# Macaron block kernel: splitting the slot-scatter and shared-store completion semaphores per staging buffer, with recomputed wait counts on every engine

A Trainium2 kernel in raw Bass, reviewed for correctness before it was run.

## The reference

~~~python
import numpy as np
import jax
import jax.numpy as jnp
def _softmax(x, axis=-1):
    return jax.nn.softmax(x, axis=axis)
def _gelu(x):
    return jax.nn.gelu(x, approximate=True)
def _silu(x):
    return jax.nn.silu(x)
def _sigmoid(x):
    return jax.nn.sigmoid(x)
def _layernorm(x, axis=-1, eps=1e-05):
    m = jnp.mean(x, axis=axis, keepdims=True)
    v = jnp.var(x, axis=axis, keepdims=True)
    return (x - m) / jnp.sqrt(v + eps)
def _scatter_add(tgt, idx, src, axis=0):
    return tgt.at[idx].add(src)
def _segment_sum(src, seg, n):
    return jax.ops.segment_sum(src, seg, n)
kernel_name = 'mk_macaron_d1_jaxref_r8_ca2da3'
def setup_inputs(seed: int=0):
    np.random.seed(seed)
    _w = jnp.asarray
    def _L0_attn_setup():
        import jax, jax.numpy as jnp
        import numpy as np
        HEADS = 16
        def _split_heads(t, h):
            b, y, hd = t.shape
            d = hd // h
            return t.reshape(b, y, h, d).transpose(0, 2, 1, 3).reshape(b * h, y, d)
        def _merge_heads(t, b, h):
            bh, y, d = t.shape
            return t.reshape(b, h, y, d).transpose(0, 2, 1, 3).reshape(b, y, h * d)
        key = jax.random.key(seed)
        ks = jax.random.split(key, 5)
        B, S, D = (8, 512, 128)
        scale = 1.0 / np.sqrt(D)
        x = jax.random.normal(ks[0], (B, S, D), dtype=jnp.float32)
        Wq = jax.random.normal(ks[1], (D, D), dtype=jnp.float32) * scale
        Wk = jax.random.normal(ks[2], (D, D), dtype=jnp.float32) * scale
        Wv = jax.random.normal(ks[3], (D, D), dtype=jnp.float32) * scale
        Wo = jax.random.normal(ks[4], (D, D), dtype=jnp.float32) * scale
        return {'x': x, 'Wq': Wq, 'Wk': Wk, 'Wv': Wv, 'Wo': Wo}
    _L0_attn_in = _L0_attn_setup()
    def _L0_ffn_setup():
        import jax, jax.numpy as jnp
        import numpy as np
        B, S, DIM = (4, 256, 128)
        E, K, HID = (8, 2, 512)
        key = jax.random.key(seed)
        ks = jax.random.split(key, 8)
        init = lambda k, sh: jax.random.normal(k, sh, jnp.float32) * 0.02
        return {'x': jax.random.normal(ks[0], (B, S, DIM), jnp.float32), 'gate_w': init(ks[1], (DIM, E)), 'gate_b': jnp.zeros((E,), jnp.float32), 'w1': init(ks[2], (E, DIM, HID)), 'b1': jnp.zeros((E, HID), jnp.float32), 'w2': init(ks[3], (E, HID, DIM)), 'b2': jnp.zeros((E, DIM), jnp.float32), 'ws1': init(ks[4], (DIM, HID)), 'bs1': jnp.zeros((HID,), jnp.float32), 'ws2': init(ks[5], (HID, DIM)), 'bs2': jnp.zeros((DIM,), jnp.float32)}
    _L0_ffn_in = _L0_ffn_setup()
    _d = {'L0_attn_x': _L0_attn_in['x'], 'L0_attn_Wq': _L0_attn_in['Wq'], 'L0_attn_Wk': _L0_attn_in['Wk'], 'L0_attn_Wv': _L0_attn_in['Wv'], 'L0_attn_Wo': _L0_attn_in['Wo'], 'L0_ffn_gate_w': _L0_ffn_in['gate_w'], 'L0_ffn_gate_b': _L0_ffn_in['gate_b'], 'L0_ffn_w1': _L0_ffn_in['w1'], 'L0_ffn_b1': _L0_ffn_in['b1'], 'L0_ffn_w2': _L0_ffn_in['w2'], 'L0_ffn_b2': _L0_ffn_in['b2'], 'L0_ffn_ws1': _L0_ffn_in['ws1'], 'L0_ffn_bs1': _L0_ffn_in['bs1'], 'L0_ffn_ws2': _L0_ffn_in['ws2'], 'L0_ffn_bs2': _L0_ffn_in['bs2']}
    _x0 = _d['L0_attn_x']
    _d['L0_attn_x'] = jax.random.normal(jax.random.fold_in(jax.random.key(seed), 1), (32, 256, 128), dtype=_x0.dtype)
    del _x0
    return _d
def reference(L0_attn_x, L0_attn_Wq, L0_attn_Wk, L0_attn_Wv, L0_attn_Wo, L0_ffn_gate_w, L0_ffn_gate_b, L0_ffn_w1, L0_ffn_b1, L0_ffn_w2, L0_ffn_b2, L0_ffn_ws1, L0_ffn_bs1, L0_ffn_ws2, L0_ffn_bs2):
    def _L0_attn_ref(x, Wq, Wk, Wv, Wo):
        import jax, jax.numpy as jnp
        import numpy as np
        HEADS = 16
        def _split_heads(t, h):
            b, y, hd = t.shape
            d = hd // h
            return t.reshape(b, y, h, d).transpose(0, 2, 1, 3).reshape(b * h, y, d)
        def _merge_heads(t, b, h):
            bh, y, d = t.shape
            return t.reshape(b, h, y, d).transpose(0, 2, 1, 3).reshape(b, y, h * d)
        b = x.shape[0]
        h = HEADS
        q = _split_heads(x @ Wq.T, h)
        k = _split_heads(x @ Wk.T, h)
        v = _split_heads(x @ Wv.T, h)
        d = q.shape[-1]
        z = jnp.einsum('byq,byk->bkq', q, k) / jnp.sqrt(jnp.asarray(d, x.dtype))
        z = jax.nn.softmax(z, axis=-1)
        z = jnp.einsum('byz,bvy->bvz', z, v)
        z = _merge_heads(z, b, h)
        return z @ Wo.T
    def _L0_ffn_ref(x, gate_w, gate_b, w1, b1, w2, b2, ws1, bs1, ws2, bs2):
        import jax, jax.numpy as jnp
        import numpy as np
        B, S, DIM = (4, 256, 128)
        E, K, HID = (8, 2, 512)
        orig_shape = x.shape
        xf = x.reshape(-1, DIM)
        logits = xf @ gate_w + gate_b
        top_w, top_i = jax.lax.top_k(logits, K)
        gw = jax.nn.softmax(top_w, axis=-1).astype(xf.dtype)
        combine = (gw[:, :, None] * jax.nn.one_hot(top_i, E, dtype=xf.dtype)).sum(axis=1)
        out = jnp.zeros_like(xf)
        for e in range(E):
            h = jax.nn.gelu(xf @ w1[e] + b1[e], approximate=False)
            out = out + combine[:, e:e + 1] * (h @ w2[e] + b2[e])
        shared = jax.nn.gelu(xf @ ws1 + bs1, approximate=False) @ ws2 + bs2
        return (out + shared).reshape(orig_shape)
    x = L0_attn_x
    x = x + 0.5 * _L0_ffn_ref(_layernorm(x, axis=-1), L0_ffn_gate_w, L0_ffn_gate_b, L0_ffn_w1, L0_ffn_b1, L0_ffn_w2, L0_ffn_b2, L0_ffn_ws1, L0_ffn_bs1, L0_ffn_ws2, L0_ffn_bs2)
    x = x + _L0_attn_ref(_layernorm(x, axis=-1), L0_attn_Wq, L0_attn_Wk, L0_attn_Wv, L0_attn_Wo)
    x = x + 0.5 * _L0_ffn_ref(_layernorm(x, axis=-1), L0_ffn_gate_w, L0_ffn_gate_b, L0_ffn_w1, L0_ffn_b1, L0_ffn_w2, L0_ffn_b2, L0_ffn_ws1, L0_ffn_bs1, L0_ffn_ws2, L0_ffn_bs2)
    return x
_drawn_inputs = setup_inputs
def setup_inputs(seed=0):
    import zlib
    import numpy as np
    out = dict(_drawn_inputs(seed))
    spreads = {'L0_ffn_gate_b': (0.0, 0.1),
     'L0_ffn_b1': (0.0, 0.416),
     'L0_ffn_b2': (0.0, 0.1),
     'L0_ffn_bs1': (0.0, 0.317),
     'L0_ffn_bs2': (0.0, 0.1)}
    factors = {}
    for name, (base, spread) in spreads.items():
        noise = np.random.default_rng([zlib.crc32(name.encode()), seed]).standard_normal(out[name].shape)
        drawn = base * np.exp(spread * noise) if base else spread * noise
        out[name] = jnp.asarray(drawn.astype(out[name].dtype))
    for name, factor in factors.items():
        out[name] = (out[name] * factor).astype(out[name].dtype)
    return out
~~~

## The kernel before

This version failed with a semaphore race:

~~~text
SemaphoreRace: Activation (I-7425) waits for semaphore $145 scattered >= 272, which can be met by Pool (I-1657) (incremented it to 16), Pool (I-1670) (incremented it to 32), Pool (I-1673) (incremented it to 48), Pool (I-1676) (incremented it to 64), Pool (I-1679) (incremented it to 80), Pool (I-1682) (incremented it to 96), Pool (I-1685) (incremented it to 112), Pool (I-1688) (incremented it to 128), Pool (I-1691) (incremented it to 144), Pool (I-1694) (incremented it to 160), Pool (I-1697) (incremented it to 176), Pool (I-1700) (incremented it to 192), Pool (I-1703) (incremented it to 208), Pool (I-1706) (incremented it to 224), Pool (I-1709) (incremented it to 240), Pool (I-1712) (incremented it to 256), Pool (I-1715) (incremented it to 272) and also by Pool (I-1712) (incremented it to 256), Pool (I-1715) (incremented it to 272), Pool (I-1725) (incremented it to 288), Pool (I-1728) (incremented it to 304), Pool (I-1731) (incremented it to 320), Pool (I-1734) (incremented it to 336), Pool (I-1737) (incremented it to 352), Pool (I-1740) (incremented it to 368), Pool (I-1743) (incremented it to 384), Pool (I-1746) (incremented it to 400), Pool (I-1749) (incremented it to 416), Pool (I-1752) (incremented it to 432), Pool (I-1755) (incremented it to 448), Pool (I-1758) (incremented  [cut]
~~~

Parts that the change does not touch are left out, as marked.

~~~python
from contextlib import ExitStack
import numpy as np
import concourse.bass as bass
from concourse import mybir
F32 = mybir.dt.float32
BF16 = mybir.dt.bfloat16
I32 = mybir.dt.int32
ALU = mybir.AluOpType
ACT = mybir.ActivationFunctionType
AX = mybir.AxisListType
P = 128
HEAD = 8
EPS = 1e-5
BIG = 3.0e38
TILES = 8
HALF = TILES // 2
SEQS = TILES // 2
CHUNK = TILES * P
BT = 4
BLOCK = BT * P
STEPS = 8
RING = 4
AHEAD = 6
FREE = 12
HBANK = [0, 1, 2, 0, 1, 2, 0, 1, 2, 0, 1, 2, 0, 1, 2, 1]
def back(pattern, at):
    n = len(pattern)
    return next(d for d in range(1, n + 1) if pattern[(at - d) % n] == pattern[at % n])
def macaron_block(nc, x, wq, wk, wv, wo, gate_w, gate_b, w1, b1, w2, b2, ws1, bs1, ws2, bs2, out):
    batch, seq, dim = x.shape
    experts, _, hidden = w1.shape
    HC = hidden // P
    NX = experts + 1
    SH = experts
# ... lines 35 to 39 left out
    SHARED = gtok // BLOCK
    ROUTED = (2 * gtok - experts) // BLOCK + experts
    NB = per_group * STEPS
    RT = NB - SHARED
    assert RT >= ROUTED and dim == P and seq == 2 * P and HC == 4
    assert SHARED == STEPS
    CAP = gtok + BLOCK
    DUMMY = experts * CAP
    SROW = DUMMY + BLOCK
    NR = SROW + gtok
    NE = 4 * NB + 8
    K2 = 2 * TILES
    E_BASE = float(np.exp(1.0))
    EXP_BASE = float(np.exp(1.0 / np.sqrt(HEAD)))
    with ExitStack() as ctx:
        def sb(name, shape, dt=F32):
            return ctx.enter_context(nc.sbuf_tensor(name, shape, dt))
        def sem(name):
            return ctx.enter_context(nc.semaphore(name))
        def psum(name, shape, dt=F32):
            return ctx.enter_context(nc.psum_tensor(name, shape, dt))
        xbuf = nc.dram_tensor("slots_in", [4 * NR, 2 * P], BF16, kind="Internal").ap()
        ybuf = [nc.dram_tensor(f"slots_out{g}", [NB * BLOCK, P], F32, kind="Internal").ap() for g in range(groups)]
        X = sb("X", [P, chunks * TILES, P])
# ... lines 64 to 89 left out
        nidx = sb("nidx", [1, RT])
        zero = sb("zero", [P, BT, 2 * P], BF16)
        xin = sb("xin", [P, RING, BT, 2 * P], BF16)
        xT = sb("xT", [P, RING, 2, BLOCK], BF16)
        g32 = sb("g32", [P, 2, HC, BLOCK])
        gh = sb("gh", [P, 2, HC, BLOCK], BF16)
        gl = sb("gl", [P, 2, HC, BLOCK], BF16)
        yT = sb("yT", [P, 2, BLOCK])
        yout = sb("yout", [P, RING, BT, P])
        etab = sb("etab", [1, NE], I32)
        rtab = sb("rtab", [1, NE], I32)
# ... lines 101 to 105 left out
        xnT = sb("xnT", [P, CHUNK])
        xhl = sb("xhl", [P, 2, TILES, 2 * P], BF16)
        lg = sb("lg", [P, TILES, experts])
        lg2 = sb("lg2", [P, TILES, experts])
# ... lines 110 to 121 left out
        pick = sb("pick", [P, 2, TILES, experts])
        idx = sb("idx", [P, 2, K2], I32)
        pos = sb("pos", [P, per_group, K2])
        posge = sb("posge", [P, per_group * K2, experts])
        shift = sb("shift", [P, per_group * K2])
        hop = sb("hop", [P, experts])
        gix = sb("gix", [P, chunks, K2], I32)
        gidx = sb("gidx", [P, 2, K2], I32)
        wts = sb("wts", [P, 2, chunks * TILES])
        yg = sb("yg", [P, 2, K2, P])
        ysh = sb("ysh", [P, TILES, P])
        gram = sb("gram", [P, SEQS, P])
# ... lines 134 to 148 left out
        cnt_i = sb("cnt_i", [P, experts], I32)
        nb_i = sb("nb_i", [P, experts], I32)
        nb = sb("nb", [P, experts])
        cumm = sb("cumm", [1, experts, experts])
        cum = sb("cum", [1, experts])
        le = sb("le", [1, RT, experts])
        le2 = sb("le2", [1, RT, experts])
        en = sb("en", [1, RT])
        cp = sb("cp", [1, RT])
        bi = sb("bi", [1, RT])
        ok = sb("ok", [1, RT])
        bo = sb("bo", [1, RT])
        ro = sb("ro", [1, RT])
        hps = [psum(f"hps{i}", [P, BLOCK]) for i in range(3)]
        ytps = psum("ytps", [P, BLOCK])
        yps = psum("yps", [P, BT, P])
        tps = psum("tps", [P, 2, BT, P], BF16)
        c0 = psum("c0", [P, HALF, P])
        c1 = psum("c1", [P, SEQS, P])
        xload = [sem(f"xload{i}") for i in range(groups)]
        wload = [sem(f"wload{i}") for i in range(2)]
        w_hi, w_lo = sem("w_hi"), sem("w_lo")
        aload = sem("aload")
        const_ready, pool_order = sem("const_ready"), sem("pool_order")
        wT_ready, wT_sb = sem("wT_ready"), sem("wT_sb")
        zero_ready = sem("zero_ready")
        block_in = [sem(f"block_in{i}") for i in range(RING)]
        turned, xT_ready = sem("turned"), sem("xT_ready")
        up_done, gelu_done = sem("up_done"), sem("gelu_done")
        hi0_done, hi1_done, lo_done = sem("hi0_done"), sem("hi1_done"), sem("lo_done")
        down_done, yT_ready, y_turned, y_ready = sem("down_done"), sem("yT_ready"), sem("y_turned"), sem("y_ready")
        y_stored = [sem(f"y_stored{i}") for i in range(RING)]
        dve_order = sem("dve_order")
        var_ready, rstd_ready, xn_ready = sem("var_ready"), sem("rstd_ready"), sem("xn_ready")
        xn_turned, xnT_ready = sem("xn_turned"), sem("xnT_ready")
        split_hi, split_lo = sem("split_hi"), sem("split_lo")
        gate_done, assign_ready, rank_done = sem("gate_done"), sem("assign_ready"), sem("rank_done")
        dlog_ready, edl_ready, idx_ready = sem("dlog_ready"), sem("edl_ready"), sem("idx_ready")
        scattered, shared_stored = sem("scattered"), sem("shared_stored")
        sums_ready, count_done, table_ready, padded = sem("sums_ready"), sem("count_done"), sem("table_ready"), sem("padded")
        gidx_ready, gathered = sem("gidx_ready"), [sem(f"gathered{i}") for i in range(2)]
        shared_back, combined = sem("shared_back"), sem("combined")
        gram_done, gram_sb, a_done, a_sb = sem("gram_done"), sem("gram_sb"), sem("a_done"), sem("a_sb")
        scores_done, hd_ready, exp_ready, prob_ready = sem("scores_done"), sem("hd_ready"), sem("exp_ready"), sem("prob_ready")
        ct_done, ct_sb, weff_done, weff_sb = sem("ct_done"), sem("ct_sb"), sem("weff_done"), sem("weff_sb")
        att_done, att_added = sem("att_done"), sem("att_added")
        stored, passed = sem("stored"), sem("passed")
        x_v = x.rearrange("(c b) (p j) d -> c p b j d", b=SEQS, j=2)
        def norm_count(L, s, which):
            if L < 2:
                return s + L * per_group
            return s * 2 + (2 * per_group + (L - 2) * 2 * per_group + which)
        def chunk_of(L, s):
            return s + (L % groups) * per_group
        def parity(L, s):
            return (s + 1) % 2 if L == 0 else 0
        def wait_apart(eng, sem, value):
            eng.wait_ge(sem, value)
            eng.sem_inc(passed, 1)
        def look_up(eng, table, n, most):
            return nc.values_load(table[0:1, bass.ds(n, 1)], engines=[eng.engine], min_val=0, max_val=most,
                                  skip_runtime_bounds_check_because="the table is built from counts that bound its values")
        def buffer_free(eng, sem, per_stage, L, s):
            if L == 0 and s < 2:
                return
            before = s - 1 if L == 0 else s + L * per_group
            eng.wait_ge(sem, before * per_stage + 16)
        block = ctx.enter_context(nc.Block())
        @block.sync
        def _(sp):
            for t in range(RING):
                sp.sem_inc(y_stored[t], 16)
            sp.sem_inc(shared_stored, 16)
            def load_x(c):
                sp.dma_start(X[:, c * TILES:(c + 1) * TILES, :].rearrange("p (b j) d -> p b j d", b=SEQS),
                             x_v[c]).then_inc(xload[c // per_group], 16)
            def load_expert(n):
                e = SH if n == 0 else n - 1
                if n >= 2:
                    sp.wait_ge(w_lo, 2 * (n - 1))
                sp.dma_start(wst[:, n % 2, 0, :], ws1 if e == SH else w1[e]).then_inc(wload[n % 2], 16)
                sp.dma_start(wst[:, n % 2, 1, :].rearrange("p (j d) -> p j d", j=HC),
                             (ws2 if e == SH else w2[e]).rearrange("(j p) d -> p j d", p=P)).then_inc(wload[n % 2], 16)
            def store_shared(L, s):
                wait_apart(sp, split_lo, s + (L * per_group + 1))
                row = s * CHUNK + ((L * NR) + SROW)
                sp.dma_start(xbuf[bass.ds(row, CHUNK), :].rearrange("(p t) d -> p t d", t=TILES),
                             xhl[:, parity(L, s), :, :]).then_inc(shared_stored, 16)
            def load_block(n, slot):
                if not isinstance(n, int) or n >= RING:
                    wait_apart(sp, turned, n + (FREE - RING + 1))
                row = look_up(sp, rtab, n, 4 * NR - BLOCK)
                sp.dma_start(xin[:, slot, :, :], xbuf[bass.ds(row, BLOCK), :].rearrange("(p j) d -> p j d", j=BT))\
                    .then_inc(block_in[slot], 16)
            def store_block(L, s, u):
                n = s * STEPS + ((L - 1) * NB + u)
                wait_apart(sp, y_ready, n + (1 + FREE))
                row = s * (STEPS * BLOCK) + u * BLOCK
                sp.dma_start(ybuf[(L - 1) % groups][bass.ds(row, BLOCK), :].rearrange("(p j) d -> p j d", j=BT),
                             yout[:, u % RING, :, :]).then_inc(y_stored[u % RING], 16)
            def pad_slots(L):
                sp.wait_ge(table_ready, L + 1)
                for e in range(experts):
                    row = look_up(sp, padrow, e, 4 * NR - BLOCK)
                    sp.dma_start(xbuf[bass.ds(row, BLOCK), :].rearrange("(p j) d -> p j d", j=BT), zero[:, :, :])\
                        .then_inc(padded, 16)
            def fetch_shared(L, s):
                wait_apart(sp, combined, s + ((L - 2) * per_group + FREE))
                sp.dma_start(ysh[:, :, :], ybuf[L % groups][bass.ds(s * CHUNK, CHUNK), :].rearrange("(p t) d -> p t d", t=TILES))\
                    .then_inc(shared_back, 16)
            def store_chunk(L, s):
                c = chunk_of(L, s)
                wait_apart(sp, combined, s + ((L - 2) * per_group + FREE + 1))
                for b in range(SEQS):
                    src = X[:, bass.ds(c * TILES + 2 * b, 2), :]
                    dst = out[bass.ds(c * SEQS + b, 1)].rearrange("a (p j) d -> (a p) j d", j=2)
                    sp.dma_start(dst, src).then_inc(stored, 16)
            for c in range(per_group):
                load_x(c)
                if c == 0:
                    for n, w in enumerate((wq, wk, wv, wo)):
                        sp.dma_start(watt[:, n, :], w).then_inc(aload, 16)
                    sp.dma_start(gw[:, :], gate_w).then_inc(aload, 16)
                    sp.dma_start(gb[:, :], gate_b.rearrange("(a e) -> a e", a=1).to_broadcast([P, experts])).then_inc(aload, 16)
                    sp.dma_start(b1row[0:experts * HC, :], b1.rearrange("e (j p) -> (e j) p", p=P)).then_inc(aload, 16)
                    sp.dma_start(b1row[experts * HC:NX * HC, :], bs1.rearrange("(j p) -> j p", p=P)).then_inc(aload, 16)
                    sp.dma_start(b2row[0:experts, :], b2).then_inc(aload, 16)
                    sp.dma_start(b2row[experts:NX, :], bs2.rearrange("(a d) -> a d", a=1)).then_inc(aload, 16)
            load_expert(0)
            load_expert(1)
            for c in range(per_group, chunks):
                load_x(c)
            sp.wait_ge(const_ready, 1)
            for g in range(1, 4):
                sp.dma_start(xbuf[g * NR + DUMMY:g * NR + DUMMY + BLOCK, :].rearrange("(p j) d -> p j d", j=BT),
                             zero[:, :, :]).then_inc(zero_ready, 16)
            for s in range(per_group):
                store_shared(0, s)
                load_expert(2 * s + 2) if 2 * s + 2 < NX else None
                load_expert(2 * s + 3) if 2 * s + 3 < NX else None
            sp.wait_ge(zero_ready, 48)
            sp.wait_ge(scattered, 16)
            sp.wait_ge(shared_stored, 16 * (per_group + 1))
            sp.wait_ge(const_ready, 2)
            sp.sem_inc(turned, FREE)
            for n in range(AHEAD):
                load_block(n, n % RING)
            for L in range(1, 6):
                if L < 5:
                    pad_slots(L - 1)
                    sp.wait_ge(padded, 16 * experts * L)
                if L >= 2:
                    for t in range(RING):
                        sp.wait_ge(y_stored[t], 16 * (NB // RING * (L - 1) + 1))
                with sp.Fori(0, per_group) as s:
                    if L < 4:
                        wait_apart(sp, shared_stored, s * 16 + (16 * (per_group * L + 1)))
                    if L >= 2:
                        fetch_shared(L, s)
                    if L < 5:
                        for u in range(STEPS):
                            n = s * STEPS + ((L - 1) * NB + u)
                            if u + AHEAD == STEPS:
                                if L < 4:
                                    wait_apart(sp, scattered, s * (16 * K2) + (16 * K2 * per_group * L + 16))
                                else:
                                    sp.wait_ge(scattered, 16 * K2 * per_group * 4 + 16)
                            load_block(n + AHEAD, (u + AHEAD) % RING)
                            store_block(L, s, u)
                    if L < 4:
                        store_shared(L, s)
                    if L >= 4:
                        store_chunk(L, s)
            sp.wait_ge(stored, 16 * SEQS * chunks)
            for t in range(RING):
                sp.wait_ge(y_stored[t], 16 * (NB // RING * 4 + 1))
            for t in range(RING):
                sp.wait_ge(block_in[t], 16 * (NB // RING * 4 + 1 + (t < AHEAD - RING)))
        @block.gpsimd
        def _(pool):
            pool.memset(zero[:, :, :], 0.0).then_inc(const_ready, 1)
            order = [0]
            def put(inst):
                order[0] += 1
                inst.then_inc(pool_order, 1)
            put(pool.memset(mhalf[:, :], -0.5))
            put(pool.memset(ebase[:, :], E_BASE))
            put(pool.memset(idf[:, :], 0.0))
            put(pool.memset(idb[:, :], 0.0))
            put(pool.memset(etab[:, :], SH))
            put(pool.memset(onesb[:, :], 1.0))
            put(pool.memset(upper[:, :], 0.0))
            put(pool.memset(mask[:, :], 1.0))
            put(pool.memset(tri[:, :, :], 1.0))
            put(pool.memset(expbase[:, :], EXP_BASE))
            put(pool.memset(asum[:, :], 0.0))
            put(pool.memset(rtab[:, :], DUMMY))
            put(pool.iota(rev[:, :], [[-1, experts]], base=experts, channel_multiplier=0, allow_small_or_imprecise_dtypes=True))
            put(pool.iota(ecap[:, :], [[CAP, experts]], base=0, channel_multiplier=0, allow_small_or_imprecise_dtypes=True))
            put(pool.iota(nidx[:, :], [[1, RT]], base=0, channel_multiplier=0, allow_small_or_imprecise_dtypes=True))
            pool.wait_ge(pool_order, order[0])
            for g in range(4):
                put(pool.iota(rtab[:, g * NB:g * NB + SHARED], [[BLOCK, SHARED]], base=g * NR + SROW, channel_multiplier=0))
            for m in (idf, idb):
                put(pool.affine_select(out=m[:, :], in_=m[:, :], compare_op=ALU.not_equal, fill=1.0, base=0,
                                       pattern=[[-1, P]], channel_multiplier=1))
            put(pool.affine_select(out=upper[:, :], in_=upper[:, :], compare_op=ALU.is_ge, fill=1.0, base=0,
                                   pattern=[[-1, P]], channel_multiplier=1))
            put(pool.affine_select(out=tri[:, :, :], in_=tri[:, :, :], compare_op=ALU.is_ge, fill=0.0, base=0,
                                   pattern=[[1, experts], [-1, experts]], channel_multiplier=0))
            mk = mask[:, :].rearrange("p (k i) -> p k i", i=HEAD)
            put(pool.affine_select(out=mk, in_=mk, compare_op=ALU.is_ge, fill=0.0, base=0,
                                   pattern=[[-HEAD, P // HEAD], [0, HEAD]], channel_multiplier=1))
            pool.wait_ge(pool_order, order[0])
            pool.affine_select(out=mk, in_=mk, compare_op=ALU.is_ge, fill=0.0, base=HEAD - 1,
                               pattern=[[HEAD, P // HEAD], [0, HEAD]], channel_multiplier=-1).then_inc(const_ready, 1)
            pool.dma_start(xbuf[DUMMY:DUMMY + BLOCK, :].rearrange("(p j) d -> p j d", j=BT), zero[:, :, :]).then_inc(scattered, 16)
            pool.sem_inc(combined, FREE)
            def root(n):
                pool.wait_ge(var_ready, n + 1)
                pool.tensor_tensor(rstd[:, :], ve[:, :], mhalf[:, :], ALU.pow).then_inc(rstd_ready, 1)
            def gate_exp(r):
                pool.wait_ge(dlog_ready, r + 1)
                pool.tensor_tensor(edl[:, :], ebase[:, :], dlog[:, :], ALU.pow).then_inc(edl_ready, 1)
            def head_exp(t):
                pool.wait_ge(hd_ready, t + 1)
                pool.tensor_tensor(hex_[:, :, :], expbase[:, :].rearrange("p (b i) -> p b i", b=SEQS), hd2[:, :, :], ALU.pow)\
                    .then_inc(exp_ready, 1)
            def scatter(r, par):
                pool.wait_ge(split_lo, r + 1)
                wait_apart(pool, idx_ready, r + 1)
                for a in range(K2):
                    pool.indirect_dma_start(xbuf[:, :], bass.IndirectOffsetOnAxis(idx[:, par, a:a + 1], 0),
                                            xhl[:, par, a % TILES, :], None).then_inc(scattered, 16)
            def gather(L, s, par=0):
                k = s + (L - 2) * per_group
                c = chunk_of(L, s)
                pool.wait_ge(combined, k + (FREE - (1 if L == 5 and s > 0 else 0)))
                pool.wait_ge(table_ready, L - 1)
                pool.tensor_copy(gidx[:, par, :], gix[:, bass.ds(c, 1), :].rearrange("p a k -> p (a k)")).then_inc(gidx_ready, 1)
                wait_apart(pool, gidx_ready, k + 1)
                for a in range(K2):
                    pool.indirect_dma_start(yg[:, par, a, :], None, ybuf[L % groups][:, :],
                                            bass.IndirectOffsetOnAxis(gidx[:, par, a:a + 1], 0)).then_inc(gathered[par], 16)
            for s in range(per_group):
                root(norm_count(0, s, 1))
                if s > 0:
                    scatter(s - 1, parity(0, s - 1))
                gate_exp(s)
            with pool.Fori(0, per_group) as s:
                root(norm_count(1, s, 1))
                scatter(s + (per_group - 1), 0)
                gate_exp(s + per_group)
            for L in range(2, 6):
                if L == 4:
                    scatter(4 * per_group - 1, 0)
                for t in range(RING):
                    pool.wait_ge(y_stored[t], 16 * (NB // RING * (L - 1) + 1))
                gather(L, 0)
                def rest(s, last):
                    if L < 4:
                        root(norm_count(L, s, 0))
                        scatter(s + (L * per_group - 1), 0)
                        head_exp(s + (L - 2) * per_group)
                    if not last:
                        gather(L, s + 1)
                    if L < 4:
                        root(norm_count(L, s, 1))
                        gate_exp(s + L * per_group)
                if L < 5:
                    with pool.Fori(0, per_group - 1) as s:
                        rest(s, False)
                    rest(per_group - 1, True)
                else:
                    for s in range(1, per_group):
                        gather(L, s, s % 2)
            pool.wait_ge(scattered, 16 + 16 * K2 * per_group * 4)
        @block.tensor
        def _(pe):
            pe.wait_ge(aload, 160)
            pe.wait_ge(const_ready, 2)
            for n, m in enumerate((0, 1, 3)):
                pe.transpose(c0[:, n, :], watt[:, m, :], idf[:, :])
            pe.transpose(c0[:, 3, 0:NX * HC], b1row[:, :], idf[0:NX * HC, 0:NX * HC])
            pe.transpose(c0[:, 3, NX * HC:NX * HC + NX], b2row[:, :], idf[0:NX, 0:NX]).then_inc(wT_ready, 1)
            pe.wait_ge(wT_sb, 5)
            def turn_half(n, h):
                pe.wait_ge(xn_ready, n + 1)
                if h == 1:
                    pe.wait_ge(xnT_ready, n * 2 + 1)
                for t in range(HALF):
                    last = pe.transpose(c0[:, t, :], xn[:, h * HALF + t, :], idf[:, :])
                last.then_inc(xn_turned, 1)
            def gate(n, r):
                pe.wait_ge(xnT_ready, n * 2 + 2)
                for t in range(TILES):
                    last = pe.matmul(c1[:, 0, t * experts:(t + 1) * experts], xnT[:, t * P:(t + 1) * P], gw[:, :],
                                     start=True, stop=True)
                last.then_inc(gate_done, 1)
            def rank(r):
                pe.wait_ge(assign_ready, r + 1)
                o = c1[:, 0, 0:TILES * experts].rearrange("p (t e) -> p t e", t=TILES)
                pe.matmul(o, upper[:, :], assign[:, :, :], start=True, stop=False)
                pe.matmul(o, onesb[:, :], asum[:, :].unsqueeze(1).to_broadcast([P, TILES, experts]), start=False, stop=False)
                for t in range(1, TILES):
                    last = pe.matmul(o[:, t:, :], onesb[:, :], assign[:, 0:TILES - t, :], start=False, stop=t == TILES - 1)
                last.then_inc(rank_done, 1)
            def count(L):
                pe.wait_ge(sums_ready, L + 1)
                pe.matmul(c1[:, 0, 0:experts], onesb[:, :], asum[:, :], start=True, stop=True).then_inc(count_done, 1)
            def att_gram(n, t):
                pe.wait_ge(xn_ready, n + 1)
                for b in range(SEQS):
                    for j in range(2):
                        v = xn[:, 2 * b + j, :]
# ... lines 464 to 470 left out
            def att_out(n, t, h):
                if h == 0:
                    pe.wait_ge(weff_sb, t + 1)
                    pe.wait_ge(xnT_ready, n * 2 + 2)
                else:
                    pe.wait_ge(att_added, t * 2 + 1)
                for a in range(HALF):
# ... lines 478 to 480 left out
            def turn_block(n, slot, landed):
                pe.wait_ge(block_in[slot], landed)
                pe.wait_ge(xT_ready, n + FREE)
                for h in range(2):
                    for j in range(BT):
                        last = pe.transpose(tps[:, h, j, :], xin[:, slot, j, h * P:(h + 1) * P], idb[:, :])
                last.then_inc(turned, 1)
# ... lines 488 to 499 left out
            def turn_y(n, u):
                pe.wait_ge(yT_ready, n + (1 + FREE))
                pe.wait_ge(y_ready, n + FREE)
                for t in range(BT):
                    last = pe.transpose(yps[:, t, :], yT[:, u % 2, t * P:(t + 1) * P], idf[:, :])
                last.then_inc(y_turned, 1)
            def down(n, u, e):
# ... lines 507 to 519 left out
                last.then_inc(down_done, 1)
            pe.sem_inc(down_done, FREE)
            for s in range(per_group):
                n1 = norm_count(0, s, 1)
# ... lines 524 to 571 left out
        def _(act):
# ... lines 573 to 577 left out
            def weights_high(n):
                e = SH if n == 0 else n - 1
                act.wait_ge(wload[n % 2], 32 * (n // 2 + 1))
                act.activation(w1h[:, e, :], wst[:, n % 2, 0, :], ACT.Copy).then_inc(w_hi, 1)
                act.activation(w2h[:, e, :], wst[:, n % 2, 1, :], ACT.Copy).then_inc(w_hi, 1)
            def split_high(L, s):
                act.wait_ge(xn_ready, norm_count(L, s, 1) + 1)
                buffer_free(act, scattered, 16 * K2, L, s)
                buffer_free(act, shared_stored, 16, L, s)
                act.activation(xhl[:, parity(L, s), :, 0:P], xn[:, :, :], ACT.Copy).then_inc(split_hi, 1)
            def take_xnT(n, h):
                act.wait_ge(xn_turned, n * 2 + (h + 2))
# ... lines 590 to 609 left out
            def take_y(n, u, stored_before):
                act.wait_ge(y_turned, n + (1 + FREE))
                act.wait_ge(y_stored[u % RING], stored_before)
                act.activation(yout[:, u % RING, :, :], yps[:, :, :], ACT.Copy).then_inc(y_ready, 1)
            act.sem_inc(xn_turned, 1)
            act.sem_inc(gelu_done, FREE)
            act.sem_inc(y_ready, FREE)
            act.sem_inc(yT_ready, FREE)
            act.sem_inc(y_turned, FREE)
            weights_high(0)
            for s in range(per_group):
# ... lines 621 to 662 left out
        def _(dve):
# ... lines 664 to 670 left out
            def weights_low(n):
                e = SH if n == 0 else n - 1
                dve.wait_ge(w_hi, 2 * n + 2)
                dve.tensor_tensor(w1l[:, e, :], wst[:, n % 2, 0, :], w1h[:, e, :], ALU.subtract).then_inc(w_lo, 1)
                dve.tensor_tensor(w2l[:, e, :], wst[:, n % 2, 1, :], w2h[:, e, :], ALU.subtract).then_inc(w_lo, 1)
            def tile_of(c, t):
                return X[:, bass.ds(c * TILES + t, 1), :].rearrange("p a d -> p (a d)")
            def stats(c, n):
                for t in range(TILES):
# ... lines 680 to 683 left out
                settle()
                dve.tensor_scalar(ve[:, :], mv[:, :, 1], EPS, None, ALU.add).then_inc(var_ready, 1)
            def normalise(c, n):
                dve.wait_ge(rstd_ready, n + 1)
# ... lines 688 to 692 left out
            def split_low(L, s):
                par = parity(L, s)
                dve.wait_ge(split_hi, s + (L * per_group + 1))
                dve.tensor_tensor(xhl[:, par, :, P:2 * P], xn[:, :, :], xhl[:, par, :, 0:P], ALU.subtract).then_inc(split_lo, 1)
            def over_e(ap):
                return ap.unsqueeze(2).to_broadcast([P, TILES, experts])
            def over_t(ap):
                return ap.unsqueeze(1).to_broadcast([P, TILES, experts])
            def choose(k, src):
                step(dve.reduce_max(m12[:, k, :], src, AX.X))
# ... lines 703 to 722 left out
            def slots(L, s):
                r = s + L * per_group
                dve.wait_ge(rank_done, r + 1)
                buffer_free(dve, scattered, 16 * K2, L, s)
                step(dve.tensor_tensor(rk[:, :, :], c1[:, 0, 0:TILES * experts].rearrange("p (t e) -> p t e", t=TILES),
                                       over_t(ecap[:, :]), ALU.add))
# ... lines 729 to 737 left out
                settle()
                dve.tensor_scalar(idx[:, parity(L, s), :], here.rearrange("p a k -> p (a k)"), float(L * NR), None, ALU.add)\
                    .then_inc(idx_ready, 1)
            def weights(L, s):
                c = chunk_of(L, s)
                dve.wait_ge(edl_ready, s + (L * per_group + 1))
                step(dve.tensor_scalar(den[:, :], edl[:, :], 1.0, None, ALU.add))
                settle()
                step(dve.reciprocal(rden[:, :], den[:, :]))
                settle()
                w = [wts[:, k, bass.ds(c * TILES, TILES)] for k in range(2)]
                step(dve.tensor_scalar(w[0], rden[:, :], 0.5, None, ALU.mult))
                step(dve.scalar_tensor_tensor(w[1], edl[:, :], 0.5, rden[:, :], ALU.mult, ALU.mult))
            ROUTE_STEPS = 2 * TILES + 12 + 5 + 4
            COMBINE_STEPS = 2 * TILES
            ATT_STEPS = 2 * TILES + 6 + 2
            def table(L):
                def bc(ap, n):
                    return ap.unsqueeze(1).to_broadcast([ap.shape[0], n, experts])
                dve.wait_ge(count_done, L + 1)
                step(dve.tensor_copy(cnt[:, :], c1[:, 0, 0:experts]))
                step(dve.memset(asum[:, :], 0.0))
                settle()
                step(dve.tensor_scalar(cnt_i[:, :], cnt[:, :], float(BLOCK - 1), None, ALU.add))
                step(dve.tensor_tensor(padf[:, :], cnt[0:1, :], ecap[0:1, :], ALU.add))
                settle()
                step(dve.tensor_scalar(padrow[:, :], padf[:, :], float(L * NR), None, ALU.add))
                step(dve.tensor_scalar(nb_i[:, :], cnt_i[:, :], BLOCK.bit_length() - 1, None, ALU.arith_shift_right))
                settle()
                step(dve.tensor_copy(nb[:, :], nb_i[:, :]))
# ... lines 768 to 778 left out
                step(dve.reduce_sum(cp[:, :], le2[:, :, :], AX.X))
                step(dve.tensor_scalar(ok[:, :], en[:, :], float(experts), float(BLOCK), ALU.is_lt, ALU.mult))
                settle()
                step(dve.tensor_tensor(bi[:, :], nidx[:, :], cp[:, :], ALU.subtract))
# ... lines 783 to 787 left out
                step(dve.tensor_tensor(rtab[:, L * NB + SHARED:(L + 1) * NB], ro[:, :], bo[:, :], ALU.add))
                step(dve.memset(hop[:, 0:1], float(SHARED * BLOCK)))
                step(dve.tensor_scalar(hop[:, 1:experts], nb[:, 0:experts - 1], float(BLOCK), -float(CAP), ALU.mult, ALU.add))
                allpos = pos[:, :, :].rearrange("p c k -> p (c k)")
                n = per_group * K2
                step(dve.tensor_tensor(posge[:, :, :], allpos.unsqueeze(2).to_broadcast([P, n, experts]), bc(ecap[:, :], n), ALU.is_ge))
                settle()
# ... lines 795 to 801 left out
            TABLE_STEPS = 24
            def note_sums():
                settle()
                dve.tensor_copy(arow[:, 0:1], asum[:, 0:1]).then_inc(sums_ready, 1)
            def combine(L, s, par=0, times=None):
                k = s + (L - 2) * per_group
                c = chunk_of(L, s)
                dve.wait_ge(gathered[par], (k + 1 if times is None else times) * (16 * K2))
                dve.wait_ge(shared_back, k * 16 + 16)
                xc = [tile_of(c, t) for t in range(TILES)]
                for ch in range(2):
                    for t in range(TILES):
                        step(dve.scalar_tensor_tensor(xc[t], yg[:, par, ch * TILES + t, :], wts[:, ch, bass.ds(c * TILES + t, 1)],
                                                      xc[t], ALU.mult, ALU.add))
                    settle()
# ... lines 817 to 854 left out
            def split_block(n, u):
# ... lines 856 to 861 left out
                dve.tensor_tensor(gl[:, g, 2:4, :], g32[:, g, 2:4, :], gh[:, g, 2:4, :], ALU.subtract).then_inc(lo_done, 1)
            dve.sem_inc(xT_ready, FREE)
            dve.wait_ge(const_ready, 2)
            dve.wait_ge(aload, 160)
# ... lines 866 to 893 left out
            for L in range(1, 5):
                per = {1: ROUTE_STEPS, 2: ROUTE_STEPS + COMBINE_STEPS + ATT_STEPS, 3: ROUTE_STEPS + COMBINE_STEPS + ATT_STEPS,
                       4: COMBINE_STEPS}[L]
                with dve.Fori(0, per_group) as s:
# ... lines 898 to 905 left out
                    elif L < 4:
                        pieces = {0: lambda: (combine(L, s), stats(c, n0)), 1: lambda: normalise(c, n0),
# ... lines 908 to 911 left out
                                  15: lambda: (slots(L, s), weights(L, s))}
                    else:
                        pieces = {6: lambda: combine(L, s)}
                    for u in range(STEPS):
# ... lines 916 to 929 left out
            for s in range(per_group):
                Order.base, Order.n = total, 0
                combine(5, s, s % 2, 3 * per_group + s // 2 + 1 if s % 2 == 0 else s // 2 + 1)
                total += COMBINE_STEPS
_INS = ['L0_attn_x', 'L0_attn_Wq', 'L0_attn_Wk', 'L0_attn_Wv', 'L0_attn_Wo', 'L0_ffn_gate_w', 'L0_ffn_gate_b',
        'L0_ffn_w1', 'L0_ffn_b1', 'L0_ffn_w2', 'L0_ffn_b2', 'L0_ffn_ws1', 'L0_ffn_bs1', 'L0_ffn_ws2', 'L0_ffn_bs2']
def kernel(**inputs):
# ... lines 937 to 942 left out
    for name in _INS:
        a = _np.ascontiguousarray(inputs[name])
        arrays[f"in_{name}_dram"] = a
        args.append(nc.dram_tensor(f"in_{name}_dram", a.shape, _mybir.dt.from_np(a.dtype), kind="ExternalInput").ap())
    shape = arrays["in_L0_attn_x_dram"].shape
    args.append(nc.dram_tensor("out_0_dram", shape, _mybir.dt.float32, kind="ExternalOutput").ap())
    macaron_block(nc, *args)
    r = _run(nc, [arrays], core_ids=[0])
    return r.results[0]["out_0_dram"]
~~~

## The change

During stage 0 the normalised activations are staged in two alternating halves of `xhl` and `idx`. One chunk can then be scattered to its expert slots while the next is prepared. The change gives each half its own `scattered` and `shared_stored` semaphore, so a wait for one buffer's DMAs counts only that buffer's DMAs. `first_buffer(L)` gives the number of chunks before stage L that used buffer 0, and the waits of the later stages are rewritten with it.

~~~diff
--- before.py
+++ after.py
@@ -183,9 +183,9 @@
         xn_turned, xnT_ready = sem("xn_turned"), sem("xnT_ready")
         split_hi, split_lo = sem("split_hi"), sem("split_lo")
         gate_done, assign_ready, rank_done = sem("gate_done"), sem("assign_ready"), sem("rank_done")
         dlog_ready, edl_ready, idx_ready = sem("dlog_ready"), sem("edl_ready"), sem("idx_ready")
-        scattered, shared_stored = sem("scattered"), sem("shared_stored")
+        scattered, shared_stored = [[sem(f"{what}{i}") for i in range(2)] for what in ("scattered", "shared_stored")]
         sums_ready, count_done, table_ready, padded = sem("sums_ready"), sem("count_done"), sem("table_ready"), sem("padded")
         gidx_ready, gathered = sem("gidx_ready"), [sem(f"gathered{i}") for i in range(2)]
         shared_back, combined = sem("shared_back"), sem("combined")
         gram_done, gram_sb, a_done, a_sb = sem("gram_done"), sem("gram_sb"), sem("a_done"), sem("a_sb")
@@ -207,19 +207,22 @@
             eng.sem_inc(passed, 1)
         def look_up(eng, table, n, most):
             return nc.values_load(table[0:1, bass.ds(n, 1)], engines=[eng.engine], min_val=0, max_val=most,
                                   skip_runtime_bounds_check_because="the table is built from counts that bound its values")
-        def buffer_free(eng, sem, per_stage, L, s):
-            if L == 0 and s < 2:
-                return
-            before = s - 1 if L == 0 else s + L * per_group
-            eng.wait_ge(sem, before * per_stage + 16)
+        def first_buffer(L):
+            return (L * per_group) - 2
+        def buffer_free(eng, sems, per_stage, L, s):
+            if L == 0:
+                if s >= 2:
+                    eng.wait_ge(sems[parity(L, s)], per_stage + (0 if parity(L, s) else 16))
+            else:
+                eng.wait_ge(sems[0], s * per_stage + (first_buffer(L) * per_stage + 16))
         block = ctx.enter_context(nc.Block())
         @block.sync
         def _(sp):
             for t in range(RING):
                 sp.sem_inc(y_stored[t], 16)
-            sp.sem_inc(shared_stored, 16)
+            sp.sem_inc(shared_stored[0], 16)
             def load_x(c):
                 sp.dma_start(X[:, c * TILES:(c + 1) * TILES, :].rearrange("p (b j) d -> p b j d", b=SEQS),
                              x_v[c]).then_inc(xload[c // per_group], 16)
             def load_expert(n):
@@ -232,9 +235,9 @@
             def store_shared(L, s):
                 wait_apart(sp, split_lo, s + (L * per_group + 1))
                 row = s * CHUNK + ((L * NR) + SROW)
                 sp.dma_start(xbuf[bass.ds(row, CHUNK), :].rearrange("(p t) d -> p t d", t=TILES),
-                             xhl[:, parity(L, s), :, :]).then_inc(shared_stored, 16)
+                             xhl[:, parity(L, s), :, :]).then_inc(shared_stored[parity(L, s)], 16)
             def load_block(n, slot):
                 if not isinstance(n, int) or n >= RING:
                     wait_apart(sp, turned, n + (FREE - RING + 1))
                 row = look_up(sp, rtab, n, 4 * NR - BLOCK)
@@ -286,10 +289,12 @@
                 store_shared(0, s)
                 load_expert(2 * s + 2) if 2 * s + 2 < NX else None
                 load_expert(2 * s + 3) if 2 * s + 3 < NX else None
             sp.wait_ge(zero_ready, 48)
-            sp.wait_ge(scattered, 16)
-            sp.wait_ge(shared_stored, 16 * (per_group + 1))
+            sp.wait_ge(scattered[0], 16)
+            for i in range(2):
+                sp.wait_ge(shared_stored[i], 32 + (0 if i else 16))
+            sp.wait_ge(scattered[1], 2 * 16 * K2)
             sp.wait_ge(const_ready, 2)
             sp.sem_inc(turned, FREE)
             for n in range(AHEAD):
                 load_block(n, n % RING)
@@ -301,19 +306,19 @@
                     for t in range(RING):
                         sp.wait_ge(y_stored[t], 16 * (NB // RING * (L - 1) + 1))
                 with sp.Fori(0, per_group) as s:
                     if L < 4:
-                        wait_apart(sp, shared_stored, s * 16 + (16 * (per_group * L + 1)))
+                        wait_apart(sp, shared_stored[0], s * 16 + (16 * (first_buffer(L) + 1)))
                     if L >= 2:
                         fetch_shared(L, s)
                     if L < 5:
                         for u in range(STEPS):
                             n = s * STEPS + ((L - 1) * NB + u)
                             if u + AHEAD == STEPS:
                                 if L < 4:
-                                    wait_apart(sp, scattered, s * (16 * K2) + (16 * K2 * per_group * L + 16))
+                                    wait_apart(sp, scattered[0], s * (16 * K2) + (16 * K2 * first_buffer(L) + 16))
                                 else:
-                                    sp.wait_ge(scattered, 16 * K2 * per_group * 4 + 16)
+                                    sp.wait_ge(scattered[0], 16 * K2 * first_buffer(4) + 16)
                             load_block(n + AHEAD, (u + AHEAD) % RING)
                             store_block(L, s, u)
                     if L < 4:
                         store_shared(L, s)
@@ -361,9 +366,9 @@
                                    pattern=[[-HEAD, P // HEAD], [0, HEAD]], channel_multiplier=1))
             pool.wait_ge(pool_order, order[0])
             pool.affine_select(out=mk, in_=mk, compare_op=ALU.is_ge, fill=0.0, base=HEAD - 1,
                                pattern=[[HEAD, P // HEAD], [0, HEAD]], channel_multiplier=-1).then_inc(const_ready, 1)
-            pool.dma_start(xbuf[DUMMY:DUMMY + BLOCK, :].rearrange("(p j) d -> p j d", j=BT), zero[:, :, :]).then_inc(scattered, 16)
+            pool.dma_start(xbuf[DUMMY:DUMMY + BLOCK, :].rearrange("(p j) d -> p j d", j=BT), zero[:, :, :]).then_inc(scattered[0], 16)
             pool.sem_inc(combined, FREE)
             def root(n):
                 pool.wait_ge(var_ready, n + 1)
                 pool.tensor_tensor(rstd[:, :], ve[:, :], mhalf[:, :], ALU.pow).then_inc(rstd_ready, 1)
@@ -378,9 +383,9 @@
                 pool.wait_ge(split_lo, r + 1)
                 wait_apart(pool, idx_ready, r + 1)
                 for a in range(K2):
                     pool.indirect_dma_start(xbuf[:, :], bass.IndirectOffsetOnAxis(idx[:, par, a:a + 1], 0),
-                                            xhl[:, par, a % TILES, :], None).then_inc(scattered, 16)
+                                            xhl[:, par, a % TILES, :], None).then_inc(scattered[par], 16)
             def gather(L, s, par=0):
                 k = s + (L - 2) * per_group
                 c = chunk_of(L, s)
                 pool.wait_ge(combined, k + (FREE - (1 if L == 5 and s > 0 else 0)))
@@ -421,9 +426,9 @@
                     rest(per_group - 1, True)
                 else:
                     for s in range(1, per_group):
                         gather(L, s, s % 2)
-            pool.wait_ge(scattered, 16 + 16 * K2 * per_group * 4)
+            pool.wait_ge(scattered[0], 16 + 16 * K2 * first_buffer(4))
         @block.tensor
         def _(pe):
             pe.wait_ge(aload, 160)
             pe.wait_ge(const_ready, 2)
~~~

## The check

The check is the build for the chip, then a run in the instruction-level simulator with its race detector on. The run must end, and the outputs must be finite and agree with the reference within bounds. The ways it can end:

A. it passes
B. a data race: two accesses to the same memory (SBUF, PSUM or DRAM) that nothing orders, a PSUM bank conflict among them
C. a semaphore race: a wait that different increments can meet, or an increment or clear that is not ordered with a wait and can change what the wait sees
D. deadlock or hang: instructions wait on each other for ever, whether the build finds the cycle, the simulator stops, or the run times out
E. NaN or inf turns up in an output or on the way
F. wrong values: finite, but they differ from the reference by more than the check allows
G. a read of memory that was never written or still holds another tile's data, or an access out of bounds
H. the build refuses the kernel: no space, an operand or instruction that the hardware rules do not allow, or a check of the builder such as low-precision accumulation
I. the chip stops the program with an error

## The review, before the run

Constants: 32 sequences at four per chunk give 8 chunks. With two groups, `per_group` = 4, `NB` = 32, `K2` = 16, so one scatter adds 256. `parity` gives 1,0,1,0 for stage 0 and 0 afterwards.

**scattered[1].** Only r=0 and r=2 increment it. At s=2, ACT and DVE wait for `per_stage` = 256, which is r=0 alone. Scatter r=2 needs `split_lo` 3 and `idx_ready` 3, both produced after those waits, so it cannot help meet them. SP waits for `2 * 16 * K2` = 512, the final total. Safe.

**scattered[0].** It takes the dummy-row DMA (16), r=1, r=3, and then every later stage.
- At s=3 the wait is 256+16 = 272, exactly the dummy plus r=1. Scatter r=3 follows that wait through `split_lo` and `idx_ready`.
- At L=1, s=0 the wait is 2·256+16 = 528. Each further trip adds 256.
- At L=4, `first_buffer(4)` = 14 gives 3600, the true total: 2+12 scatters plus 16. The closing Pool wait uses the same value.

SP's waits inside the loop may run beside the next batch. That batch starts only after ACT and DVE have seen the same threshold, so it cannot replace a missing earlier increment.

`sp.wait_ge(scattered[0], 16)` looks weak, because r=1 could also meet it. SP has already waited for `split_lo` 4 in `store_shared(0, 3)`, which follows ACT's wait for 272. The threshold is therefore already known to be met.

**shared_stored.** Buffer 0 starts at 16 from `sem_inc`, then gets s=1 and s=3, reaching 48. Buffer 1 reaches 32. The prologue waits `32 + (0 if i else 16)` match. ACT's waits are 16 for s=2 and 32 for s=3. The loop wait `16 * (first_buffer(L) + 1)` is 48, 112 and 176 at s=0 of L=1,2,3, which are the true totals.

**Buffer reuse.** `split_high` rewrites `xhl[par]` only after that buffer's scatter and shared store. `split_low` follows through `split_hi`. `slots` rewrites `idx[par]` after the same scatter wait. Stage 0, s=3 and stage 1, s=0 share buffer 0 and are ordered by 528 and 48.

**DRAM visibility of the scatters.** Routed block 8 is first loaded at L=1, u=2. By then SP has seen scattered[1] ≥ 512 and scattered[0] ≥ 528, covering all four stage-0 scatters.

**Deadlock.** The new early SP wait needs scatter r=2. Pool issues it in the static prologue after `root(3)`. Every expert load the prologue needs is already issued by then. The loop waits need no scatters beyond those they needed before.

**Other DMA semaphores.** `gathered` is already split; L=5 waits for 13 and 14 batches on one and 1 and 2 on the other. The final `block_in` counts of 34, 34, 33, 33 agree with 134 loads. The shown callers pass the new lists to `buffer_free`. Arithmetic, shapes and dtypes do not change.

**Least trusted place.** The last shared store, `store_shared(3, 3)`, brings shared_stored[0] to 240, yet the largest wait anywhere is 224. `if L < 4` skips the loop wait at L=4. There `load_block(102)` and `load_block(103)` read stage-3 shared rows 3072–4095, which that store wrote.

Between them SP waits for `padded` ≥ 512 from pads issued later. Per the Trainium skill's "DMA: Bandwidth & Descriptors", each engine's semaphore write is strongly ordered behind that engine's earlier writes. Both transfers span 128 partitions and so 16 engines, so the data has landed on the chip. A checker that orders only explicit increment–wait pairs would call this a DRAM race.

The gap is inherited, and the tail-specific code suggests this loop has run to its end before. The old failure stopped early, however, and is no evidence for L=4.

Chances: A 0.62, B 0.17, C 0.09, D 0.03, E 0.01, F 0.04, G 0.02, H 0.01, I 0.01.

Forecast: A.

## The result

The version passed the check.

## Why

The old report fixes what had to change. In the old `buffer_free`, 272 is `before * per_stage + 16` with `before` = 1, which is stage 0, trip s=2. Counting Pool increments, I-1657 is the dummy-row DMA. I-1670 to I-1715, three apart, are the sixteen DMAs of scatter r=0.

The tool's second set goes on to I-1725, the next increment after that batch, so the first of scatter r=1. One semaphore counted both buffers, and a mix of r=0 and r=1 completions could reach 272 with some of r=0 still in flight. "DMA: Bandwidth & Descriptors" in the Trainium skill asks for one semaphore per in-flight slot for this reason.

**Stage 0, buffer 1.** `.then_inc(scattered[par], 16)` puts r=0 and r=2 on `scattered[1]`. The s=2 waits are for 256, exactly r=0. Scatter r=2 first waits for `split_lo` 3 and `idx_ready` 3. The first follows ACT's wait through `split_hi`, and the second follows DVE's own wait. No later batch can fill the count. Had `(0 if parity(L, s) else 16)` added 16 for both buffers, the wait would be 272. Scatter r=2 would have to supply 16 of that while waiting behind it: a deadlock (not run).

**Stage 0, buffer 0.** The dummy DMA and r=1 give 16 + 256 = 272, which is the s=3 threshold. Scatter r=3 follows that wait in the same way.

**Later stages.** All use buffer 0. `first_buffer(L)` is 2, 6, 10 and 14 for L = 1 to 4, so the first scatter thresholds are 528, 1552, 2576 and 3600. Each is the dummy DMA plus all earlier buffer-0 batches. Had L=1 kept `L * per_group`, its first wait would be 1040 with only 528 available: a hang (not run). Pool's closing wait would hang likewise if it were still 4112 (not run).

**SP's scatter waits.** `sp.wait_ge(scattered[0], 16)` could in number be met by r=1. SP has by then passed `split_lo` 4 in `store_shared(0, 3)`, which follows ACT's wait for 272. The loop's scatter waits are met only when every needed batch is in, because the next batch starts behind ACT's and DVE's waits for the same value; at L=4 no batch is left to start.

**Scatter r=2 into DRAM.** Nothing else shown waits for it, since buffer 1 is not used after stage 0. `sp.wait_ge(scattered[1], 2 * 16 * K2)` closes this before routed block 8 is loaded. Without that line no wait would count scatter r=2's own increments before the routed loads (not run).

**Shared stores.** The totals are 48 and 32 after stage 0, matching the prologue. The loop waits start at 48, 112 and 176.

**Not settled.** `store_shared(3, 3)` raises `shared_stored[0]` to 240, and the highest wait is 224. No omitted line can wait on the semaphore directly: the name is now a list, and omitted lines were not changed. `load_block(102)` and `load_block(103)` read the rows it wrote. SP waits for the full `padded` count of 512 in between, and the last 128 of that count come from pads issued after the store from the same engine. The detector accepted this, but nothing shown says whether through that wait, through queue order, or because it does not check the pair. The old version had the same gap: 272 in total, 256 waited for.

## On a chip

The loads of the last shared-store rows have no wait that counts that store's own increment, so on a chip they rest on the later `padded` increments. By "DMA: Bandwidth & Descriptors" in the Trainium skill, a DMA's semaphore write lands after that SDMA engine's earlier writes. This covers the store only if the pads use every engine the store used, which the 128-partition patterns suggest and no chip run shows.

## The review in hindsight

The forecast was right. The deciding step was to ask, for each threshold, whether the next batch on the same semaphore could start before the wait passed: "Scatter r=2 needs `split_lo` 3 and `idx_ready` 3, both produced after those waits, so it cannot help meet them." That is the test the old version fails at 272. The review then matched totals at the stage boundaries and named the purpose of the new `scattered[1]` wait in SP.

Two steps were weaker. "the tail-specific code suggests this loop has run to its end before" is a guess, as the review half admits. "Both transfers span 128 partitions and so 16 engines" takes the engine count from the partitions, while the skill derives it from the slowest dimension of both patterns as the instruction carries them; the DRAM side is contiguous and its final form is not shown.

"the largest wait anywhere is 224" was stated with lines left out. For direct waits it does hold, because turning the name into a list would have forced a change on any omitted one; `buffer_free` at stage 3, s=3 also comes to 224.

## What to carry to other kernels

When DMAs from two buffers can be in flight together and a wait is to count only one buffer's, give each buffer its own completion semaphore, and check that no DMA beyond those a threshold counts can start on that semaphore until the threshold has been reached, unless the waiting engine already knows it is met. When a shared counter is split, recount every threshold on every engine with its own starting offset. Also look for the reader that relied on the combined count: the last writes of a buffer no longer used afterwards must still be covered before they are read.
